# A change to a kernel

A Trainium2 kernel in raw Bass. Each change is traced through the code before it is run; then its result is given, and at the end why.

## The inputs

From the reference program:

~~~python
kernel_name = 'mk_conv_seq_d4_conv_nchw256_r4_bf6723'
~~~

The reference program's inputs, by name, type and shape:

~~~text
x: float32 [16, 64, 32, 32]
L0_conv_w_qkv: float32 [768, 64]
L0_conv_w_proj: float32 [64, 256]
L0_conv_b_proj: float32 [64]
L0_conv_g1: float32 [64]
L0_conv_beta1: float32 [64]
L0_conv_g2: float32 [64]
L0_conv_beta2: float32 [64]
L0_conv_w1: float32 [256, 64]
L0_conv_b1: float32 [256]
L0_conv_w2: float32 [64, 256]
L0_conv_b2: float32 [64]
L1_conv_w1: float32 [64, 64, 3, 3]
L1_conv_g1: float32 [64]
L1_conv_b1: float32 [64]
L1_conv_m1: float32 [64]
L1_conv_v1: float32 [64]
L1_conv_w2: float32 [64, 64, 3, 3]
L1_conv_g2: float32 [64]
L1_conv_b2: float32 [64]
L1_conv_m2: float32 [64]
L1_conv_v2: float32 [64]
L2_conv_weight: float32 [1, 64, 1, 1]
L2_conv_bias: float32 [1, 64, 1, 1]
L3_conv_ln_w: float32 [64]
L3_conv_ln_b: float32 [64]
L3_conv_W_in: float32 [256, 64]
L3_conv_conv_w: float32 [128, 4]
L3_conv_conv_b: float32 [128]
L3_conv_W_x: float32 [36, 128]
L3_conv_W_dt: float32 [128, 4]
L3_conv_b_dt: float32 [128]
L3_conv_A_log: float32 [128, 16]
L3_conv_Dp: float32 [128]
L3_conv_W_out: float32 [64, 128]
~~~

## The kernel

This version passes the check below. Parts that the changes do not touch are left out, as marked.

~~~python
from contextlib import ExitStack
import concourse.bass as bass
from concourse import mybir
ALU = mybir.AluOpType
ACT = mybir.ActivationFunctionType
F32 = mybir.dt.float32
BF16 = mybir.dt.bfloat16
AX_X = mybir.AxisListType.X
P = 128
NB, C, IMG = 16, 64, 32
S = IMG * IMG
HALF = S // 2
PAIRS = NB // 2
EPS = 1e-5
DMA = 16
HEADS, DH = 8, 32
INNER = HEADS * DH
GH = P // DH
GROUPS = HEADS // GH
SCALE = float(DH) ** -0.5
KB = S // P
FLIGHT = 4
def for_both_images(vector):
    return vector.rearrange("(a c o) -> a c o", a=1, o=1).broadcast_to([2, C, 1])
def layer_norm_phase(nc, sem, x_d, gain, shift, mean_m, out_d):
    with ExitStack() as ctx:
        sb = lambda name, shape, dt=F32: ctx.enter_context(nc.sbuf_tensor(name, shape, dt))
# ... lines 28 to 35 left out
        stats = [ctx.enter_context(nc.psum_tensor(f"ln_stats{u}", [P, S], F32)) for u in range(FLIGHT)]
# ... lines 37 to 44 left out
        ROUNDS = PAIRS // FLIGHT
        @block.sync
        def _(sp):
            def load(i, u):
                sp.wait_ge(xc_done, FLIGHT * i + u + 1)
                sp.dma_start(x[:, u, :], xv[bass.ds(FLIGHT * i + u, 1)].rearrange("a p s -> (a p) s")).then_inc(x_in[u // 2], DMA)
            sp.dma_start(mm[:], mean_m).then_inc(consts_in, DMA)
            for u in range(FLIGHT):
                load(0, u)
            for n, v in enumerate((gain, shift)):
                sp.dma_start(gb[:, n:n + 1], for_both_images(v)).then_inc(consts_in, DMA)
            with sp.Fori(1, ROUNDS) as i:
                for u in range(FLIGHT):
                    load(i, u)
# ... lines 59 to 99 left out
                    nc.vector.tensor_tensor(xc[:, u, :], x[:, u, :], stats[u][:], ALU.subtract).then_inc(xc_done, 1)
                for u in range(FLIGHT):
                    dve.wait_ge(rstd_done, FLIGHT * i + u + 1)
                    dve.wait_ge(xn_free, FLIGHT * i + u + 1)
                    nc.vector.tensor_tensor(xn[:, u, :], xc[:, u, :], rstd[:, u, :], ALU.mult).then_inc(xhat_done, 1)
                    dve.wait_ge(xhat_done, FLIGHT * i + u + 1 + FLIGHT)
                    nc.vector.tensor_scalar(xn[:, u, :], xn[:, u, :], gb[:, 0:1], gb[:, 1:2], ALU.mult, ALU.add).then_inc(xn_done, 1)
        @block.gpsimd
        def _(pool):
            pool.sem_inc(xn_free, FLIGHT)
            with pool.Fori(0, ROUNDS) as i:
                for u in range(FLIGHT):
                    pool.wait_ge(xn_done, FLIGHT * i + u + 1)
                    pool.dma_start(ov[bass.ds(FLIGHT * i + u, 1)].rearrange("a p s -> (a p) s"), xn[:, u, :])\
                        .then_inc(stored[u // 2], DMA)
                    if u % 2:
                        pool.wait_ge(stored[u // 2], 2 * (i + 1) * DMA)
                        pool.sem_inc(xn_free, 2)
def attention_phase(nc, sem, xn_d, wqkvT, ident_bf, attn_d):
    NG = NB * GROUPS
    STEPS = 2 * KB
    LATE = 3
    SUMMED = 5
    SLOTS = 3
    extra = {0: [("q", 0), ("k", 0)], 1: [("q", 1), ("k", 1), ("den", 1)], 4: [("turn", 1)], 6: [("v", 0), ("v", 1)],
             9: [("den", 0)], 12: [("turn", 0)]}
    MADE_AHEAD = ("q", "k", "v")
    def max_quad(s):
        return (0, STEPS - LATE + s) if s < LATE else (1, s - LATE)
    def executed(stage, kind, which, s):
        ahead = kind in MADE_AHEAD or (kind == "turn" and which == 0) or (kind == "max" and s >= LATE)
        if stage == "lead":
            return ahead
        if stage == "last":
            return not ahead
        return not (stage == "first" and kind == "den" and which == 1)
    def period_units(stage):
        found, at = [], 0
        for s in range(STEPS):
            plan = [("max", h) for h in (0, 1)] + extra.get(s, []) + [("max", h) for h in (2, 3)]
            for kind, which in plan:
                if executed(stage, kind, which, s):
                    found.append((s, kind, which, at % SLOTS))
                at += 1
        return found
    UNITS = {stage: period_units(stage) for stage in ("lead", "first", "mid", "last")}
    N_MAX = {stage: sum(u[1] == "max" for u in us) for stage, us in UNITS.items()}
    N_EXTRA = {stage: len(us) - N_MAX[stage] for stage, us in UNITS.items()}
    def stage_before(stage, grp):
        if stage == "first":
            return "lead"
        return "first" if isinstance(grp, int) and grp == 1 else "mid"
    def counted_before(n, grp):
        if isinstance(grp, int) and grp <= 0:
            return n["lead"] * (grp + 1)
        return n["lead"] + n["first"] + n["mid"] * (grp - 1)
    def unit_count(stage, grp, unit):
        is_max = unit[1] == "max"
        same = [u for u in UNITS[stage] if (u[1] == "max") == is_max]
        return counted_before(N_MAX if is_max else N_EXTRA, grp) + same.index(unit) + 1
    def unit_of(stage, kind, which, s=None):
        return next(u for u in UNITS[stage] if u[1:3] == (kind, which) and s in (None, u[0]))
    def same_bank_before(stage, grp, unit):
        at = UNITS[stage].index(unit)
        for u in reversed(UNITS[stage][:at]):
            if u[3] == unit[3]:
                return stage, grp, u
        if stage == "lead":
            return None
        was = stage_before(stage, grp)
        return was, grp - 1, [u for u in UNITS[was] if u[3] == unit[3]][-1]
    with ExitStack() as ctx:
        sb = lambda name, shape, dt=F32: ctx.enter_context(nc.sbuf_tensor(name, shape, dt))
        ps = lambda name, shape: ctx.enter_context(nc.psum_tensor(name, shape, F32))
        xn = sb("at_xn", [P, S])
        w = sb("at_w", [P, 3 * INNER])
        ident = sb("at_ident", [P, P], BF16)
        ones = sb("at_ones", [P, P])
        ones_bf = sb("at_ones_bf", [P, P], BF16)
        QT = sb("at_QT", [P, 2, S])
        KT = sb("at_KT", [P, 2, S])
        QH = sb("at_QH", [P, 2, S], BF16)
        KH = sb("at_KH", [P, 2, S], BF16)
        V = sb("at_V", [P, 2, KB, P])
        probs = sb("at_probs", [P, KB, GH, HALF])
        prob_sums = sb("at_prob_sums", [P, 2, GH, HALF])
        pmax = sb("at_pmax", [P, KB, GH, 2])
        negm = sb("at_negm", [P, KB, GH, DH], BF16)
        nrow = sb("at_nrow", [P, 2, HALF], BF16)
        lden = sb("at_lden", [P, HALF])
        rden = sb("at_rden", [P, HALF])
        att = sb("at_att", [P, 2, HALF])
        sc = ps("at_sc", [P, GH, HALF])
        ring = ps("at_ring", [P, SLOTS, HALF])
        O = ps("at_O", [P, HALF])
        names = ("consts_in", "consts_set", "xn_in", "max_ready", "max_done", "extra_ready", "extra_done", "cast_done",
                 "negm_done", "sc_ready", "exp_done", "pv_done", "pool_sums", "lden_done", "rden_done", "od_free")
        (consts_in, consts_set, xn_in, max_ready, max_done, extra_ready, extra_done, cast_done, negm_done, sc_ready,
         exp_done, pv_done, pool_sums, lden_done, rden_done, od_free) = (sem(f"at_{n}") for n in names)
        att_stored = [sem(f"at_att_stored{n}") for n in range(2)]
        block = ctx.enter_context(nc.Block())
        def hs(h):
            return slice(h * HALF, (h + 1) * HALF)
        def blk(k):
            return slice(k * P, (k + 1) * P)
        def head(h):
            return slice(h * DH, (h + 1) * DH)
        def first_groups(grp):
            return isinstance(grp, int) and grp <= 0
        def casts(grp, kind, which):
            return 4 * (grp + 1) + 2 * which + "qk".index(kind) + 1
        def image_loop(eng, period):
            period(0, 0, "first")
            period(1, 1, "mid")
            with eng.Fori(0, 2) as i:
                for g in range((NB // 2 - 1) * GROUPS):
                    period((NB // 2 - 1) * GROUPS * i + GROUPS + g, g % GROUPS, "mid")
            period(NG - 2, 0, "mid")
            period(NG - 1, 1, "last")
        @block.sync
        def _(sp):
# ... lines 221 to 223 left out
            def load_x(b):
                for rows in (slice(0, C), slice(C, P)):
                    sp.dma_start(xn[rows, :], xn_d[bass.ds(b, 1)].rearrange("a c s -> (a c) s")).then_inc(xn_in, DMA)
            def store(b, g, half):
                sp.wait_ge(od_free, 2 * (GROUPS * b + g) + half + 1)
                sp.dma_start(attn_d[bass.ds(b, 1), g * P:(g + 1) * P, hs(half)].rearrange("a c s -> (a c) s"),
                             att[:, half, :]).then_inc(att_stored[half], DMA)
            def image(b, stage):
                if stage != "first":
                    store(b - 1, 1, 1)
                if stage != "last":
                    at = "first" if stage == "first" else "mid"
                    sp.wait_ge(extra_ready, unit_count(at, GROUPS * b, unit_of(at, "v", 1)))
                    load_x(b + 1)
                store(b, 0, 0)
                store(b, 0, 1)
                store(b, 1, 0)
            load_x(0)
            image(0, "first")
            with sp.Fori(0, 2) as i:
                for n in range(NB // 2 - 1):
# ... lines 245 to 250 left out
        def _(pe):
            pe.wait_ge(consts_in, 3 * DMA)
            pe.wait_ge(consts_set, 3)
            def wait_for_bank(stage, grp, unit):
                before = same_bank_before(stage, grp, unit)
                if before:
                    pe.wait_ge(max_done if before[2][1] == "max" else extra_done, unit_count(*before))
                    if before[2][1] in "qk":
                        pe.wait_ge(cast_done, casts(before[1], *before[2][1:3]))
            def maxima(stage, grp, par, s, heads):
                later, quad = max_quad(s)
                if not executed(stage, "max", heads[0], s):
                    return
                p = par if later == 0 else 1 - par
                if quad == 0 and heads[0] == 0:
                    pe.wait_ge(cast_done, 4 * (grp + later) + 4)
                for h in heads:
                    unit = unit_of(stage, "max", h, s)
                    wait_for_bank(stage, grp, unit)
                    nc.tensor.matmul(ring[:, unit[3], :], QH[head(h), p, blk(quad // 2)], KH[head(h), p, hs(quad % 2)],
                                     start=True, stop=True).then_inc(max_ready, 1)
            def project(stage, grp, par, half):
                if not executed(stage, "q", half, 0):
                    return
                if half == 0 and par == 1:
                    pe.wait_ge(xn_in, (grp + 3) * DMA)
                units = [unit_of(stage, kind, half) for kind in "qk"]
                for n, unit in enumerate(units):
                    wait_for_bank(stage, grp, unit)
                    rows = slice(n * C, (n + 1) * C)
                    at = n * INNER + (1 - par) * P
                    nc.tensor.matmul(ring[:, unit[3], :], w[rows, at:at + P], xn[rows, hs(half)],
                                     start=True, stop=True).then_inc(extra_ready, 1)
            def values_projected(stage, grp, par):
                if not executed(stage, "v", 0, 6):
                    return
                units = [unit_of(stage, "v", n) for n in range(2)]
                for unit in units:
                    wait_for_bank(stage, grp, unit)
                at = 2 * INNER + (1 - par) * P
                for k in range(KB):
                    n = k % 2
                    rows = slice(n * C, (n + 1) * C)
                    m = nc.tensor.matmul(ring[:, units[n][3], blk(k // 2)], xn[rows, blk(k)], w[rows, at:at + P],
                                         start=True, stop=True)
                    if k >= KB - 2:
                        m.then_inc(extra_ready, 1)
            def turn(stage, grp, half):
                if not executed(stage, "turn", half, 0):
                    return
                unit = unit_of(stage, "turn", half)
                wait_for_bank(stage, grp, unit)
                pe.wait_ge(negm_done, 2 * (grp + 1 - half) + half + 1)
                for k in range(KB // 2):
                    m = nc.tensor.matmul(ring[:, unit[3], blk(k)], negm[:, half * KB // 2 + k, :, :].rearrange("p h d -> p (h d)"),
                                         ident[:], start=True, stop=True)
                m.then_inc(extra_ready, 1)
            def denominators(stage, grp, half):
                if not executed(stage, "den", half, 0):
                    return
                unit = unit_of(stage, "den", half)
                wait_for_bank(stage, grp, unit)
                pe.wait_ge(pool_sums, SUMMED * (2 * (grp - half) + half + 1))
                srcs = [probs[:, k, :, :] for k in range(SUMMED + 1, KB)] + [prob_sums[:, half, :, :]]
                for n, src in enumerate(srcs):
                    for h in range(GH):
                        m = nc.tensor.matmul(ring[head(h), unit[3], :], ones[:, head(h)], src[:, h, :],
                                             start=(n == 0), stop=(n == len(srcs) - 1))
                m.then_inc(extra_ready, 1)
            def scores(stage, grp, par, s):
                half, kb = divmod(s, KB)
                if kb == 0:
                    at = stage if half else stage_before(stage, grp)
                    pe.wait_ge(extra_done, unit_count(at, grp if half else grp - 1, unit_of(at, "turn", half)))
                for h in range(GH):
                    if h % 2 == 0 and not (stage == "first" and s == 0):
                        pe.wait_ge(exp_done, 2 * (STEPS * grp + s - 1) + h // 2 + 1)
                    nc.tensor.matmul(sc[:, h, :], KT[head(h), par, blk(kb)], QT[head(h), par, hs(half)], start=True, stop=False)
                    if h % 2:
                        for of in (h - 1, h):
                            row = slice(of * DH, of * DH + 1)
                            m = nc.tensor.matmul(sc[:, of, :], ones_bf[row, :], nrow[row, half, :], start=False, stop=True)
                        m.then_inc(sc_ready, 1)
            def values(grp, par, s):
                half, kb = divmod(s, KB)
                if kb == 0 and not (isinstance(grp, int) and grp == 0 and half == 0):
                    pe.wait_ge(od_free, 2 * grp + half)
                for h in range(GH):
                    m = nc.tensor.matmul(O[head(h), :], V[:, par, kb, head(h)], probs[:, kb, h, :],
                                         start=(kb == 0), stop=(kb == KB - 1))
                m.then_inc(pv_done, 1)
            def period(grp, par, stage):
                for s in range(STEPS):
                    if stage != "lead":
                        scores(stage, grp, par, s)
                    maxima(stage, grp, par, s, (0, 1))
                    if s < 2:
                        project(stage, grp, par, s)
                    if s % KB == 1 and stage != "lead":
                        denominators(stage, grp, 1 - s // KB)
                    if s == 4 or s == 12:
                        turn(stage, grp, 1 if s == 4 else 0)
                    if s == 6:
                        values_projected(stage, grp, par)
                    if stage != "lead":
                        if s == 0:
                            if stage != "first":
                                values(grp - 1, 1 - par, STEPS - 1)
                        elif s % KB == 2:
                            values(grp, par, s - 2)
                            values(grp, par, s - 1)
                        elif s % KB != 1:
                            values(grp, par, s - 1)
                    maxima(stage, grp, par, s, (2, 3))
                if stage == "last":
                    pe.wait_ge(exp_done, 2 * STEPS * NG)
                    values(grp, par, STEPS - 1)
                    D = ring[:, 0, :]
                    pe.wait_ge(max_done, counted_before(N_MAX, grp) + N_MAX["last"])
                    pe.wait_ge(extra_done, counted_before(N_EXTRA, grp) + N_EXTRA["last"])
                    pe.wait_ge(pool_sums, SUMMED * 2 * NG)
                    srcs = [probs[:, k, :, :] for k in range(SUMMED + 1, KB)] + [prob_sums[:, 1, :, :]]
                    for n, src in enumerate(srcs):
                        for h in range(GH):
                            m = nc.tensor.matmul(D[head(h), :], ones[:, head(h)], src[:, h, :],
                                                 start=(n == 0), stop=(n == len(srcs) - 1))
                    m.then_inc(extra_ready, 1)
            pe.wait_ge(xn_in, 2 * DMA)
            period(-1, 1, "lead")
            image_loop(pe, period)
        @block.scalar
        def _(act):
            nc.scalar.preload_act_table_set("natural_log_exp_and_others")
            def take(stage, grp, unit, to, func=ACT.Copy):
                act.wait_ge(extra_ready, unit_count(stage, grp, unit))
                nc.scalar.activation(to, ring[:, unit[3], :], func).then_inc(extra_done, 1)
            def reciprocal(count):
                act.wait_ge(extra_done, count)
                nc.scalar.activation(rden[:], lden[:], ACT.Exp, scale=-1.0).then_inc(rden_done, 1)
            def period(grp, par, stage):
                for s in range(STEPS):
                    half, kb = divmod(s, KB)
                    if stage != "lead":
                        if not (stage == "first" and half == 0):
                            act.wait_ge(pv_done, STEPS * grp + s - KB + 1)
                            if kb <= SUMMED:
                                act.wait_ge(pool_sums, SUMMED * (2 * grp + half - 1) + max(kb, 1))
                        for pair in range(2):
                            act.wait_ge(sc_ready, 2 * (STEPS * grp + s) + pair + 1)
                            two = slice(2 * pair, 2 * pair + 2)
                            nc.scalar.activation(probs[:, kb, two, :].rearrange("p h q -> p (h q)"),
                                                 sc[:, two, :].rearrange("p h q -> p (h q)"), ACT.Exp,
                                                 scale=SCALE).then_inc(exp_done, 1)
                    for kind, which in extra.get(s, []):
                        if not executed(stage, kind, which, s):
                            continue
                        unit = unit_of(stage, kind, which)
                        if kind in "qk":
                            take(stage, grp, unit, {"q": QT, "k": KT}[kind][:, 1 - par, hs(which)])
                        elif kind == "v":
                            if which == 0 and stage != "lead" and stage != "first":
                                act.wait_ge(pv_done, STEPS * grp)
                            take(stage, grp, unit, V[:, 1 - par, which::2, :])
                        elif kind == "turn":
                            take(stage, grp, unit, nrow[:, which, :])
                        else:
                            if not (stage == "first"):
                                act.wait_ge(rden_done, 2 * (grp - which) + which)
                            take(stage, grp, unit, lden[:], ACT.Ln)
                            if not (stage == "first"):
                                act.wait_ge(od_free, 2 * (grp - which) + which)
                            reciprocal(unit_count(stage, grp, unit))
                if stage == "last":
                    count = counted_before(N_EXTRA, grp) + N_EXTRA["last"] + 1
                    act.wait_ge(extra_ready, count)
                    act.wait_ge(rden_done, 2 * NG - 1)
                    nc.scalar.activation(lden[:], ring[:, 0, :], ACT.Ln).then_inc(extra_done, 1)
                    act.wait_ge(od_free, 2 * NG - 1)
                    reciprocal(count)
            period(-1, 1, "lead")
            image_loop(act, period)
        @block.vector
        def _(dve):
# ... lines 434 to 436 left out
            dve.wait_ge(consts_set, 3)
            def reduce(stage, grp, s, heads):
                if not executed(stage, "max", heads[0], s):
                    return
                _, quad = max_quad(s)
                for h in heads:
                    unit = unit_of(stage, "max", h, s)
                    dve.wait_ge(max_ready, unit_count(stage, grp, unit))
                    nc.vector.tensor_reduce(pmax[:, quad // 2, h, quad % 2:quad % 2 + 1], ring[:, unit[3], :], AX_X, ALU.max,
                                            negate=True).then_inc(max_done, 1)
            def combine(stage, grp, s, half):
                if not executed(stage, "turn", half, s):
                    return
                dve.wait_ge(max_done, unit_count(stage, grp, unit_of(stage, "max", 3, s)))
                four = slice(half * KB // 2, (half + 1) * KB // 2)
                nc.vector.tensor_reduce(negm[:, four, :, 0], pmax[:, four, :, :], AX_X, ALU.min).then_inc(negm_done, 1)
            def cast(stage, grp, par, which):
                if not executed(stage, "q", which, which):
                    return
                for kind, to in (("q", QH), ("k", KH)):
                    unit = unit_of(stage, kind, which)
                    dve.wait_ge(extra_done, unit_count(stage, grp, unit))
                    nc.vector.tensor_copy(to[:, 1 - par, hs(which)], ring[:, unit[3], :]).then_inc(cast_done, 1)
            def normalise(grp, half):
                dve.wait_ge(rden_done, 2 * grp + half + 1)
                dve.wait_ge(pv_done, STEPS * grp + KB * (half + 1))
                if not (isinstance(grp, int) and grp == 0):
                    dve.wait_ge(att_stored[half], grp * DMA)
                nc.vector.tensor_tensor(att[:, half, :], rden[:], O[:], ALU.mult).then_inc(od_free, 1)
            def period(grp, par, stage):
                for s in range(STEPS):
                    if s == 2 and stage not in ("lead", "first"):
                        normalise(grp - 1, 1)
                    if s == KB + 2 and stage != "lead":
                        normalise(grp, 0)
                    reduce(stage, grp, s, (0, 1))
                    if s < 2:
                        cast(stage, grp, par, s)
                    reduce(stage, grp, s, (2, 3))
                    if s == LATE - 1:
                        combine(stage, grp, s, 1)
                    if s == LATE + KB - 1:
                        combine(stage, grp, s, 0)
                if stage == "last":
                    normalise(grp, 1)
            period(-1, 1, "lead")
            image_loop(dve, period)
        @block.gpsimd
        def _(pool):
            def period(grp, par, stage):
                for half in range(2):
                    for k in range(1, SUMMED + 1):
                        pool.wait_ge(exp_done, 2 * (STEPS * grp + KB * half + k) + 2)
                        if k > 1:
                            pool.wait_ge(pool_sums, SUMMED * (2 * grp + half) + k - 1)
                        before = probs[:, 0, :, :] if k == 1 else prob_sums[:, half, :, :]
                        nc.gpsimd.tensor_tensor(prob_sums[:, half, :, :], before, probs[:, k, :, :], ALU.add).then_inc(pool_sums, 1)
            image_loop(pool, period)
def feed_forward_conv_phase(nc, sem, attn_d, x_d, wpT, b_proj, g2, beta2, w1T, b1, w2T, b2, mean_m,
                            c1, bn1, c2, bn2, out_d, total):
    ROUNDS = PAIRS // 2
    FF = w1T.shape[1]
    M = FF // P
    PADDED = IMG + 2
    KH = 3
    with ExitStack() as ctx:
        sb = lambda name, shape, dt=F32: ctx.enter_context(nc.sbuf_tensor(name, shape, dt))
# ... lines 504 to 526 left out
        A = [ctx.enter_context(nc.psum_tensor(f"fc_A{u}", [P, S], F32)) for u in range(2)]
        B = [ctx.enter_context(nc.psum_tensor(f"fc_B{u}", [P, S], F32)) for u in range(2)]
# ... lines 529 to 543 left out
        N_MATRICES, N_VECTORS = 1 + 2 + 2 * 3, M + len(vectors)
        def hs(h):
            return slice(h * HALF, (h + 1) * HALF)
        def first(t, u, b):
            return t[0:C, u, b, 1:1 + IMG, 1:1 + IMG]
        def second(t, u, b):
            return t[C:P, u, b, 1:1 + IMG, 0:IMG]
        def lines(h):
            return slice(h * IMG // 2, (h + 1) * IMG // 2)
        def rows(b):
            return slice(b * C, (b + 1) * C)
        def img(t):
            return t.rearrange("p (r c) -> p r c", c=IMG)
        def passes(eng, a_pass):
            with eng.Fori(0, ROUNDS - 1) as i:
                a_pass((i, 0), (i, 1))
                a_pass((i, 1), (i + 1, 0))
            a_pass((ROUNDS - 1, 0), (ROUNDS - 1, 1))
            a_pass((ROUNDS - 1, 1), None)
# ... lines 563 to 566 left out
            def load(i, u):
                sp.wait_ge(y_done, 2 * i + u + 1)
                sp.wait_ge(proj_done, 2 * i + u + 1)
                for b in range(2):
                    for g in range(GROUPS):
                        sp.dma_start(att[:, u, b, g, :], av[bass.ds(2 * i + u, 1), b, g].rearrange("a q s -> (a q) s"))\
                            .then_inc(in_sem[u], DMA)
                sp.dma_start(x[:, u, :], xv[bass.ds(2 * i + u, 1)].rearrange("a p s -> (a p) s")).then_inc(in_sem[u], DMA)
# ... lines 575 to 590 left out
            def statistics(dst, src, u, done):
                for h in range(2):
                    m = nc.tensor.matmul(dst[u][:, hs(h)], mm[:], src[:, u, hs(h)], start=True, stop=True)
                m.then_inc(done, 1)
            def conv(dst, src, n, u, h):
                for t in range(2 * KH):
                    y0, x0 = h * IMG // 2 + t % KH, 2 * (t // KH)
                    for b in range(2):
                        m = nc.tensor.matmul(dst[u][rows(b), hs(h)], cw[:, n, t, :],
                                             src[:, u, b, y0:y0 + IMG // 2, x0:x0 + IMG],
                                             start=(t == 0), stop=(t == 2 * KH - 1))
                return m
            def project(i, u):
                pe.wait_ge(in_sem[u], (i + 1) * (2 * GROUPS + 1) * DMA)
                pe.wait_ge(c1_done, 4 * i + 2 * u + 2)
                for h in range(2):
                    for g in range(GROUPS):
                        for b in range(2):
                            m = nc.tensor.matmul(A[u][rows(b), hs(h)], wp[:, g, :], att[:, u, b, g, hs(h)],
                                                 start=(g == 0), stop=(g == GROUPS - 1))
                m.then_inc(proj_done, 1)
            def means(i, u):
                pe.wait_ge(y_done, 2 * i + u + 3)
                statistics(B, y, u, mean_done)
            def variances(i, u):
                pe.wait_ge(sq_done, 2 * i + u + 1)
                statistics(A, sq, u, var_done)
            def hidden(i, u):
                pe.wait_ge(yn_done, 2 * i + u + 1)
                for t in range(2 * M):
                    dst = (B, A)[t % 2]
                    if t > 1:
                        pe.wait_ge(relu_done, (2 * i + u) * 2 * M + t - 1)
                    for h in range(2):
                        m = nc.tensor.matmul(dst[u][:, hs(h)], w1[:, t // M, (t % M) * P:(t % M + 1) * P], yn[:, u, hs(h)],
                                             start=True, stop=True)
                    m.then_inc(ff1_done, 1)
            def second_layer(i, u):
                pe.wait_ge(relu_done, (2 * i + u + 1) * 2 * M)
                for h in range(2):
                    for m in range(M):
                        for b in range(2):
                            k = nc.tensor.matmul(B[u][rows(b), hs(h)], w2[:, m, :], hid[:, u, b, m, hs(h)],
                                                 start=(m == 0), stop=(m == M - 1))
                k.then_inc(ff2_done, 1)
# ... lines 636 to 662 left out
        def _(act):
# ... lines 664 to 672 left out
            def squares(i, u):
                act.wait_ge(yc_done, 2 * i + u + 1)
                nc.scalar.activation(sq[:, u, :], yc[:, u, :], ACT.Square).then_inc(sq_done, 1)
            def deviations_and_hidden(i, u):
                act.wait_ge(var_done, 2 * i + u + 1)
                nc.scalar.activation(rstd[:, u, :], A[u][:], ACT.Ln, bias=eps[:]).then_inc(ln_done, 1)
                act.wait_ge(ln_done, 2 * i + u + 1)
                nc.scalar.activation(rstd[:, u, :], rstd[:, u, :], ACT.Exp, scale=-0.5).then_inc(rstd_done, 1)
                for t in range(2 * M):
                    act.wait_ge(ff1_done, (2 * i + u) * 2 * M + t + 1)
                    nc.scalar.activation(hid[:, u, t // M, t % M, :], (B, A)[t % 2][u][:], ACT.Relu,
                                         bias=b1c[:, t % M:t % M + 1]).then_inc(relu_done, 1)
            def pad(i, u):
                act.wait_ge(y2_done, 2 * i + u + 1)
                for b in range(2):
                    m = nc.scalar.activation(first(pad1, u, b), img(y2[rows(b), u, :]), ACT.Copy)
                m.then_inc(pad1_first, 1)
            def relu_conv1(i, u, h):
                act.wait_ge(conv1_done, 4 * i + 2 * u + h + 1)
                for b in range(2):
                    m = nc.scalar.activation(first(pad2, u, b)[:, lines(h), :], img(A[u][rows(b), :])[:, lines(h), :],
                                             ACT.Relu, bias=bn[rows(b), 2:3], scale=bn[rows(b), 1:2])
                m.then_inc(c1_done, 1)
# ... lines 696 to 714 left out
        def _(dve):
# ... lines 716 to 732 left out
            def add_x(i, u):
                dve.wait_ge(proj_done, 2 * i + u + 3)
                nc.vector.scalar_tensor_tensor(out=y[:, u, :], in0=A[u][:], scalar=cols[:, 0:1], in1=x[:, u, :],
                                               op0=ALU.add, op1=ALU.add).then_inc(y_done, 1)
            def centre(i, u):
                dve.wait_ge(mean_done, 2 * i + u + 1)
                nc.vector.tensor_tensor(yc[:, u, :], y[:, u, :], B[u][:], ALU.subtract).then_inc(yc_done, 1)
            def scale(i, u):
                dve.wait_ge(rstd_done, 2 * i + u + 1)
                nc.vector.tensor_tensor(yn[:, u, :], yc[:, u, :], rstd[:, u, :], ALU.mult).then_inc(xhat_done, 1)
                dve.wait_ge(xhat_done, 2 * i + u + 1)
                nc.vector.tensor_scalar(yn[:, u, :], yn[:, u, :], cols[:, 1:2], cols[:, 2:3], ALU.mult, ALU.add)\
                    .then_inc(yn_done, 1)
            def add_y(i, u):
                dve.wait_ge(ff2_done, 2 * i + u + 1)
                nc.vector.scalar_tensor_tensor(out=y2[:, u, :], in0=B[u][:], scalar=cols[:, 3:4],
                                               in1=y[:, u, :], op0=ALU.add, op1=ALU.add).then_inc(y2_done, 1)
                dve.wait_ge(y2_done, 2 * i + u + 1)
                for b in range(2):
                    m = nc.vector.tensor_copy(second(pad1, u, b), img(y2[rows(b), u, :]))
                m.then_inc(pad1_second, 1)
            def copy_conv1(i, u, h):
                dve.wait_ge(c1_done, 4 * i + 2 * u + h + 5)
                for b in range(2):
                    m = nc.vector.tensor_copy(second(pad2, u, b)[:, lines(h), :], first(pad2, u, b)[:, lines(h), :])
                m.then_inc(pad2_second, 1)
            def a_pass(back, front):
# ... lines 760 to 794 left out
def whitening_phase(nc, sem, x_d, total, pair_m, mask_m, ident_m, centred, wm):
    NC, ITERATIONS = 16, 5
    ROUNDS = PAIRS // 2
    with ExitStack() as ctx:
        sb = lambda name, shape, dt=F32: ctx.enter_context(nc.sbuf_tensor(name, shape, dt))
# ... lines 800 to 814 left out
        turned = [ctx.enter_context(nc.psum_tensor(f"wh_turned{u}", [P, S], F32)) for u in range(2)]
        product = [ctx.enter_context(nc.psum_tensor(f"wh_product{u}", [P, P], F32)) for u in range(2)]
        small = ctx.enter_context(nc.psum_tensor("wh_small", [P, P], F32))
# ... lines 818 to 824 left out
        def _(sp):
            sp.dma_start(pm[:], pair_m).then_inc(consts_in, DMA)
            sp.dma_start(mask[:], mask_m).then_inc(consts_in, DMA)
            sp.dma_start(ident[:], ident_m).then_inc(consts_in, DMA)
            with sp.Fori(0, ROUNDS) as i:
                for u in range(2):
                    sp.wait_ge(xc_done, 2 * i + u + 1)
                    sp.dma_start(x[:, u, :], xv[bass.ds(2 * i + u, 1)].rearrange("a p s -> (a p) s")).then_inc(x_in[u], DMA)
# ... lines 833 to 851 left out
            def product_of(a, b, after, n=P):
                pe.wait_ge(dve_step, after)
                nc.tensor.matmul(small[:, 0:n], a, b, start=True, stop=True).then_inc(pe_step, 1)
# ... lines 855 to 928 left out
def whiten_norm_phase(nc, sem, x, wm, weight, bias, ln_w, ln_b, mean_m, xw_d, xn_d):
    ROUNDS = PAIRS // FLIGHT
    with ExitStack() as ctx:
        sb = lambda name, shape, dt=F32: ctx.enter_context(nc.sbuf_tensor(name, shape, dt))
# ... lines 933 to 940 left out
        bank = [ctx.enter_context(nc.psum_tensor(f"wn_bank{u}", [P, S], F32)) for u in range(FLIGHT)]
# ... lines 942 to 950 left out
        def _(sp):
            for n, v in enumerate((weight, bias, ln_w, ln_b)):
                sp.dma_start(cols[:, n:n + 1], for_both_images(v)).then_inc(consts_in, DMA)
            sp.dma_start(mm[:], mean_m).then_inc(consts_in, DMA)
            for dst in (xw_d, xn_d):
                sp.dma_start(dst[NB], x[0:C, 0, :]).then_inc(filled, DMA)
            sp.wait_ge(filled, 2 * DMA)
        @block.tensor
        def _(pe):
            pe.wait_ge(consts_in, 5 * DMA)
            with pe.Fori(0, ROUNDS) as i:
                for n, (src, done) in enumerate(((x, white_done), (xw, mean_done), (sq, var_done))):
                    for u in range(FLIGHT):
                        if n == 0:
                            pe.wait_ge(ln_done, FLIGHT * i + u + 1)
                        elif n == 1:
                            pe.wait_ge(xw_done, FLIGHT * i + u + 1)
                        else:
# ... lines 969 to 1008 left out
        def _(pool):
            pool.sem_inc(free, FLIGHT)
            with pool.Fori(0, ROUNDS) as i:
                for u in range(FLIGHT):
                    pool.wait_ge(xn_done, FLIGHT * i + u + 1)
                    for dst, src in ((xw_d, xw), (xn_d, xn)):
                        pool.dma_start(view(dst)[bass.ds(FLIGHT * i + u, 1)].rearrange("a p s -> (a p) s"), src[:, u, :])\
                            .then_inc(stored[u // 2], DMA)
                    if u % 2:
                        pool.wait_ge(stored[u // 2], 4 * (i + 1) * DMA)
                        pool.sem_inc(free, 2)
def state_space_phase(nc, sem, xn_d, xw_d, w_inT, conv_w, conv_b, w_xT, w_dtT, b_dt, a_log, d_p, w_outT,
                      select_m, ident_m, rows_d, out_d):
    DI, KC = conv_w.shape
    N = a_log.shape[1]
    R = w_dtT.shape[0]
    assert DI == P and 2 * N == 32
    DEPTH = 4
    SLOTS = 8
    B_LEAD = 6
    assert N % DEPTH == 0 and N % SLOTS == 0
    with ExitStack() as ctx:
        sb = lambda name, shape, dt=F32: ctx.enter_context(nc.sbuf_tensor(name, shape, dt))
        ps = lambda name: ctx.enter_context(nc.psum_tensor(name, [P, S], F32))
# ... lines 1033 to 1065 left out
        (cleared, consts_in, a_exp, a_set, xn_in, xw_in, aux_ready, pre_done, plain_ready, plain_done, diag_done, taps_ready, taps_done, u_done, w_in_done, gate_done, hi_done, rest_done,
         mid_done, low_done, abs_done, exp_done, soft_done, relu_done, delta_done, du_done, brow_done, rows_out, c_ready,
         first_half_done, decay_done, drive_done, state_done, seen_done, y_ready, y_step, out_ready, res_done, stored, dt_done) = (
            sem(f"ss_{n}") for n in (
                "cleared", "consts_in", "a_exp", "a_set", "xn_in", "xw_in", "aux_ready", "pre_done", "plain_ready", "plain_done", "diag_done", "taps_ready", "taps_done",
                "u_done", "w_in_done",
                "gate_done", "hi_done", "rest_done", "mid_done", "low_done", "abs_done", "exp_done", "soft_done",
                "relu_done", "delta_done", "du_done", "brow_done", "rows_out", "c_ready", "first_half_done", "decay_done", "drive_done",
                "state_done", "seen_done", "y_ready", "y_step", "out_ready", "res_done", "stored", "dt_done"))
        b_in = [sem(f"ss_b_in{n}") for n in range(SLOTS)]
        block = ctx.enter_context(nc.Block())
        def hs(h):
            return slice(h * HALF, (h + 1) * HALF)
        TURN = 3
        LEAD = DEPTH - 2
        AT_X, AT_CONV, AT_Z, AT_BC, AT_REST, AT_MID, AT_DT, AT_LOW, AT_DELTA = 6, 6, 8, 9, 10, 11, 12, 12, 13
        def loop_steps(b, par):
            return [(b, par, n) for n in range(TURN, N)] + [(b + 1, 1 - par, n) for n in range(TURN)]
        def ahead(b, par, n, k):
            return (b, par, n + k) if n + k < N else (b + 1, 1 - par, n + k - N)
        @block.sync
        def _(sp):
            def load(dst, src, b, done):
                sp.dma_start(dst, src[bass.ds(b, 1)].rearrange("a c s -> (a c) s")).then_inc(done, DMA)
            sp.sem_inc(stored, DMA)
            sp.sem_inc(rows_out, DMA)
            def load_x(b):
                load(xn[0:C, KC - 1:], xn_d, b, xn_in)
                load(xn[C:P, KC - 2:KC - 2 + S], xn_d, b, xn_in)
# ... lines 1095 to 1107 left out
            def store(b):
                sp.wait_ge(res_done, b + 2)
                sp.dma_start(out_d[bass.ds(b, 1)].rearrange("a c s -> (a c) s"), res[:]).then_inc(stored, DMA)
            def write_rows(b, par):
                sp.wait_ge(brow_done, b + 1)
                sp.dma_start(rows_d[par], brow[:, par, :]).then_inc(rows_out, DMA)
            def spread_b(b, par, n):
                if n == 0:
                    sp.wait_ge(rows_out, (b + 2) * DMA)
                if isinstance(b, int) and b == 0:
                    if n >= SLOTS:
                        sp.wait_ge(drive_done, n - SLOTS + 1 + DEPTH)
                else:
                    sp.wait_ge(drive_done, b * N + n - SLOTS + 1 + DEPTH)
                sp.dma_start(bsb[:, n % SLOTS, :], rows_d[par, n:n + 1, :].broadcast_to([P, S])).then_inc(b_in[n % SLOTS], DMA)
            def step(b, par, n):
                if n == AT_REST:
                    write_rows(b + 1, 1 - par)
                spread_b(*ahead(b, par, n, B_LEAD))
                if n == TURN:
                    sp.wait_ge(gate_done, b + 1)
                    load_x(b + 1)
            def between(b, par):
                store(b)
                load(xw[:, 1 - par, :], xw_d, b + 1, xw_in)
# ... lines 1133 to 1149 left out
        def _(pe):
# ... lines 1151 to 1159 left out
            def unit(b, par, k):
                if k == 0:
                    pe.wait_ge(xn_in, (b + 1) * 2 * DMA)
                    if not isinstance(b, int):
                        pe.wait_ge(res_done, b)
                        pe.wait_ge(relu_done, b)
                    for h in range(2):
                        for k in range(KC // 2):
                            m = nc.tensor.matmul(aux[:, hs(h)], w_taps[:, k, :], xn[:, h * HALF + 2 * k:(h + 1) * HALF + 2 * k],
                                                 start=(k == 0), stop=(k == KC // 2 - 1))
                elif k == 1:
                    pe.wait_ge(pre_done, b + 1)
                    for h in range(2):
                        m = nc.tensor.matmul(aux[:, hs(h)], w_in[0:C, DI:2 * DI], xn[0:C, KC - 1 + h * HALF:KC - 1 + (h + 1) * HALF],
                                             start=True, stop=True)
                elif k == 2:
                    pe.wait_ge(gate_done, b + 1)
                    pe.wait_ge(u_done, b + 1)
# ... lines 1178 to 1186 left out
            pe.sem_inc(y_ready, DEPTH)
            def spread(dst, first, b, par, n):
                for h in range(2):
                    m = nc.tensor.matmul(dst[:, hs(h)], select[:, first + n, :], bc[0:3 * 2 * N, par, hs(h)],
                                         start=True, stop=True)
                return m
            def add_state(b, par, n):
                pe.wait_ge(seen_done, b * N + n + 2)
                if n == 0:
                    pe.wait_ge(y_step, b + 1)
                    for h in range(2):
                        nc.tensor.matmul(Y[:, hs(h)], diag[:, KC, :], u_in[:, par, hs(h)], start=True, stop=False)
                for h in range(2):
                    m = nc.tensor.matmul(Y[:, hs(h)], ident[:], seen[:, n % DEPTH, hs(h)], start=False, stop=(n == N - 1))
                m.then_inc(y_ready, 1)
            def step(b, par, n):
                if n == 0:
                    pe.wait_ge(low_done, b + 1)
                pe.wait_ge(seen_done, b * N + n + 1)
                spread(Cp, N, b, par, n).then_inc(c_ready, 1)
                for at, k in ((AT_X, 0), (AT_Z, 1), (AT_BC, 2), (AT_DT, 3)):
                    if n == at:
                        unit(b + 1, 1 - par, k)
# ... lines 1210 to 1232 left out
        def _(act):
            def take_x(b):
                act.wait_ge(aux_ready, 4 * b + 1)
                nc.scalar.activation(pre[:], aux[:], ACT.Identity, bias=cols[:, 0:1]).then_inc(pre_done, 1)
            def gates(b, par):
                act.wait_ge(aux_ready, 4 * b + 2)
                nc.scalar.activation(gate[:, par, :], aux[:], ACT.Silu).then_inc(gate_done, 1)
                act.wait_ge(pre_done, b + 1)
                nc.scalar.activation(u_in[:, par, :], pre[:], ACT.Silu).then_inc(u_done, 1)
                nc.scalar.preload_act_table_set("natural_log_exp_and_others")
            def take_dt(b, par):
                act.wait_ge(aux_ready, 4 * b + 3)
                nc.scalar.activation(bc[0:2 * N, par, :], aux[0:2 * N, :], ACT.Copy).then_inc(hi_done, 1)
                nc.scalar.activation(dt[2 * N:2 * N + R, :], aux[2 * N:2 * N + R, :], ACT.Copy).then_inc(dt_done, 1)
            def take_b(b, par):
                act.wait_ge(rest_done, b + 1)
                act.wait_ge(rows_out, b * DMA)
                nc.scalar.activation(brow[:, par, :], aux[0:N, :], ACT.Copy).then_inc(brow_done, 1)
            def middles(b, par):
                act.wait_ge(rest_done, b + 1)
                nc.scalar.activation(bc_mid[:], bc_rest[:], ACT.Copy).then_inc(mid_done, 1)
                nc.scalar.activation(bc[2 * N:4 * N, par, :], bc_rest[:], ACT.Copy).then_inc(mid_done, 1)
            def softplus(b):
                act.wait_ge(aux_ready, 4 * b + 4)
                if not isinstance(b, int):
                    act.wait_ge(delta_done, b)
                nc.scalar.activation(soft[0][:], aux[:], ACT.Abs, bias=cols[:, 1:2]).then_inc(abs_done, 1)
                nc.scalar.activation(lin[:], aux[:], ACT.Relu, bias=cols[:, 1:2]).then_inc(relu_done, 1)
                act.wait_ge(abs_done, b + 1)
                nc.scalar.activation(soft[0][:], soft[0][:], ACT.Exp, scale=-1.0).then_inc(exp_done, 1)
                act.wait_ge(exp_done, b + 1)
                nc.scalar.activation(soft[1][:], soft[0][:], ACT.Ln, bias=1.0).then_inc(soft_done, 1)
            act.wait_ge(plain_ready, 1)
# ... lines 1266 to 1281 left out
            def take_out(b):
                act.wait_ge(out_ready, b + 1)
                act.wait_ge(stored, (b + 1) * DMA)
                nc.scalar.activation(res[:], aux[0:C, :], ACT.Copy).then_inc(res_done, 1)
            def make_decay(b, par, n):
                if n == 0:
                    act.wait_ge(delta_done, b + 1)
                for h in range(2):
                    if not (isinstance(b, int) and b == 0 and n == 0):
                        if h == 0:
                            act.wait_ge(first_half_done, b * N + n)
                        else:
                            act.wait_ge(state_done, b * N + n + DEPTH)
                    nc.scalar.activation(decay[:, hs(h)], delta[:, par, hs(h)], ACT.Exp, scale=a_neg[:, n:n + 1])\
                        .then_inc(decay_done, 1)
# ... lines 1297 to 1330 left out
            def take_rest(b, par):
                dve.wait_ge(hi_done, b + 1)
                nc.vector.tensor_tensor(bc_rest[:], aux[0:2 * N, :], bc[0:2 * N, par, :], ALU.subtract).then_inc(rest_done, 1)
# ... lines 1334 to 1336 left out
            def scan(b, par, n):
                dve.wait_ge(drive_done, b * N + n + 1 + DEPTH)
                now = state[:, n % 2, :]
                dve.wait_ge(decay_done, 2 * (b * N + n) + 1)
                nc.vector.tensor_tensor_scan(now[:, hs(0)], decay[:, hs(0)], drive[:, n % DEPTH, hs(0)], 0.0,
                                             ALU.mult, ALU.add).then_inc(first_half_done, 1)
                dve.wait_ge(first_half_done, b * N + n + 1)
                dve.wait_ge(decay_done, 2 * (b * N + n) + 2)
                nc.vector.tensor_tensor_scan(now[:, hs(1)], decay[:, hs(1)], drive[:, n % DEPTH, hs(1)], now[:, HALF - 1:HALF],
                                             ALU.mult, ALU.add).then_inc(state_done, 1)
            def see(b, par, n):
                dve.wait_ge(state_done, b * N + n + 1 + DEPTH)
                dve.wait_ge(c_ready, b * N + n + 1)
                dve.wait_ge(y_ready, b * N + n + 1)
                nc.vector.tensor_tensor(seen[:, n % DEPTH, :], state[:, n % 2, :], Cp[:], ALU.mult).then_inc(seen_done, 1)
            def finish(b, par, n):
                if n == 0:
                    dve.wait_ge(y_ready, (b + 1) * N + DEPTH)
                    nc.vector.tensor_tensor(yv[:], gate[:, par, :], Y[:], ALU.mult).then_inc(y_step, 1)
            def prepare(b, par, n):
                if n == AT_REST:
                    take_rest(b, par)
# ... lines 1359 to 1374 left out
            def make_drive(b, par, n):
                if n == 0:
                    pool.wait_ge(du_done, b + 1)
                pool.wait_ge(b_in[n % SLOTS], (N // SLOTS * b + n // SLOTS + 1) * DMA)
                pool.wait_ge(state_done, b * N + n + 1)
                nc.gpsimd.tensor_tensor(drive[:, n % DEPTH, :], du[:, par, :], bsb[:, n % SLOTS, :], ALU.mult).then_inc(drive_done, 1)
            def low(b, par):
                pool.wait_ge(mid_done, 2 * b + 2)
                nc.gpsimd.tensor_tensor(bc[4 * N:6 * N, par, :], bc_rest[:], bc_mid[:], ALU.subtract).then_inc(low_done, 1)
                pool.wait_ge(low_done, b + 1)
            def make_du(b, par):
                pool.wait_ge(soft_done, b + 1)
                pool.wait_ge(relu_done, b + 1)
                nc.gpsimd.tensor_tensor(delta[:, par, :], lin[:], soft[1][:], ALU.add).then_inc(delta_done, 1)
                pool.wait_ge(delta_done, b + 1)
                pool.wait_ge(u_done, b + 1)
                nc.gpsimd.tensor_tensor(du[:, par, :], delta[:, par, :], u_in[:, par, :], ALU.mult).then_inc(du_done, 1)
            def step(b, par, n):
                make_drive(*ahead(b, par, n, LEAD))
# ... lines 1394 to 1409 left out
def conv_transformer_ssm(nc, a, out):
    with ExitStack() as ctx:
        def sem(name):
            return ctx.enter_context(nc.semaphore(name))
        def scratch(name, shape):
            return nc.dram_tensor(name, shape, F32, kind="Internal").ap()
# ... lines 1416 to 1421 left out
        total = ctx.enter_context(nc.sbuf_tensor("total", [P, 1], F32))
        wm = ctx.enter_context(nc.sbuf_tensor("wm", [P, P], F32))
# ... lines 1424 to 1430 left out
        with nc.sbuf_tensor("x_centred", [P, PAIRS, S], F32) as centred:
# ... lines 1432 to 1437 left out
def kernel(**inputs):
# ... lines 1439 to 1456 left out
    arrays["select_m"] = np.repeat(np.tile(np.eye(32), (3, 1))[:, :, None], P, axis=2).astype(ml_dtypes.bfloat16)
    nc = bacc.Bacc("TRN2", target_bir_lowering=False, num_devices=1)
    sent, args = {}, {}
    for name, v in arrays.items():
        v = np.ascontiguousarray(v)
        sent[f"in_{name}"] = v
        args[name] = nc.dram_tensor(f"in_{name}", v.shape, mybir.dt.from_np(v.dtype), kind="ExternalInput").ap()
    out = nc.dram_tensor("out", (NB, C, IMG, IMG), F32, kind="ExternalOutput").ap()
# ... lines 1465 to 1468 left out
~~~

## The check

Each version is built for the chip and then run in the instruction-level simulator with its race detector on. The run must end, and the outputs must be finite and agree with the reference within bounds. A version can fail by a data race, a semaphore race, a deadlock, NaN or inf, wrong values, a read of memory that it has not written, or a refusal by the build. The simulator fills memory that was never written with NaN and refuses most reads of bytes that still belong to an earlier tile.

## Change 1, to the kernel above

~~~diff
--- before.py
+++ after.py
@@ -317,12 +317,12 @@
                         m = nc.tensor.matmul(ring[head(h), unit[3], :], ones[:, head(h)], src[:, h, :],
                                              start=(n == 0), stop=(n == len(srcs) - 1))
                 m.then_inc(extra_ready, 1)
-            def scores(stage, grp, par, s):
+            def scores(stage, grp, par, s, heads):
                 half, kb = divmod(s, KB)
-                if kb == 0:
+                if kb == 0 and heads[0] == 0:
                     at = stage if half else stage_before(stage, grp)
                     pe.wait_ge(extra_done, unit_count(at, grp if half else grp - 1, unit_of(at, "turn", half)))
-                for h in range(GH):
+                for h in heads:
                     if h % 2 == 0 and not (stage == "first" and s == 0):
                         pe.wait_ge(exp_done, 2 * (STEPS * grp + s - 1) + h // 2 + 1)
                     nc.tensor.matmul(sc[:, h, :], KT[head(h), par, blk(kb)], QT[head(h), par, hs(half)], start=True, stop=False)
@@ -342,7 +342,18 @@
             def period(grp, par, stage):
                 for s in range(STEPS):
                     if stage != "lead":
-                        scores(stage, grp, par, s)
+                        scores(stage, grp, par, s, (0, 1))
+                        if not (stage == "first" and s == 0) and s % KB != 1:
+                            pe.wait_ge(exp_done, 2 * (STEPS * grp + s))
+                        if s == 0:
+                            if stage != "first":
+                                values(grp - 1, 1 - par, STEPS - 1)
+                        elif s % KB == 2:
+                            values(grp, par, s - 2)
+                            values(grp, par, s - 1)
+                        elif s % KB != 1:
+                            values(grp, par, s - 1)
+                        scores(stage, grp, par, s, (2, 3))
                     maxima(stage, grp, par, s, (0, 1))
                     if s < 2:
                         project(stage, grp, par, s)
@@ -352,15 +363,6 @@
                         turn(stage, grp, 1 if s == 4 else 0)
                     if s == 6:
                         values_projected(stage, grp, par)
-                    if stage != "lead":
-                        if s == 0:
-                            if stage != "first":
-                                values(grp - 1, 1 - par, STEPS - 1)
-                        elif s % KB == 2:
-                            values(grp, par, s - 2)
-                            values(grp, par, s - 1)
-                        elif s % KB != 1:
-                            values(grp, par, s - 1)
                     maxima(stage, grp, par, s, (2, 3))
                 if stage == "last":
                     pe.wait_ge(exp_done, 2 * STEPS * NG)
~~~

### Trace

1. The hunks in order.
 - `scores` gains `heads`. The `turn` wait on `extra_done` now needs `heads[0] == 0`, and the loop is `for h in heads`. It touches `sc`, `exp_done`, `sc_ready`.
 - `period` on the tensor queue issues scores for (0, 1), a new `exp_done` wait, the `values` calls, then scores for (2, 3), all before the maxima. It touches `O`, `probs`, `V`, `pv_done`, `od_free`.
 - The old `values` block between `values_projected` and `maxima(..., (2, 3))` goes away. No wait stood in that block itself.

2. Constants: S=1024, HALF=512, KB=8, STEPS=16, GH=4. `sc` holds four 2 KiB banks, one per head; `O` has its own bank.

3. Is every head still scored, with its negated maximum? For heads (0, 1), h=1 is odd and runs `for of in (h - 1, h)`, closing heads 0 and 1, then increments `sc_ready`. For (2, 3), h=3 does the same. That is two increments per step, matching `2 * (STEPS * grp + s) + pair + 1`. The `turn` wait is passed before heads 2 and 3 on the same queue, so dropping it there removes nothing.

4. Is `probs` complete when `values` reads it? Formerly the head-2 wait, `2 * (STEPS * grp + s - 1) + 1 + 1`, came first. The new wait `2 * (STEPS * grp + s)` is the same number.
 - grp=0, s=2: count 4; steps 0 and 1 have both pairs done, and values 0 and 1 run.
 - grp=5, s=0: count 160, both pairs of step 15 of group 4 done; `values(4, ..., 15)` reads slot 7.
 - s=9: no `values`, no new wait; the head-2 wait still precedes `denominators`.
 - s=0 of "first": neither wait nor values.
 - The last step 15 keeps its final `exp_done` wait.

5. Can the new wait hang? Exponentials of step s-1 need both `sc_ready` counts of s-1, issued in the preceding step, `pv_done >= 16*grp + s - 8`, and early pool sums. Values only up to step s-9 are needed, and those lie well behind on the tensor queue. Extras of step s-1 follow its exponentials, so the count does not depend on them.

6. Can `od_free`, now ahead of pair (2, 3) and the maxima, close a cycle? At s=2, `values(grp, par, 0)` waits for `2 * grp`, given by `normalise(grp - 1, 1)`. That call opens vector step 2, before `reduce` of step 2, so the delayed maxima are not needed. It waits for:
 - `pv_done >= 16*grp`, whose last matmul went out at tensor step 0;
 - `rden_done >= 2*grp`, from the den 1 extra at scalar step 1, whose matmuls are issued at tensor step 1;
 - `att_stored[1]`, whose earlier store needs an older `od_free`.
 Vector steps 0 and 1 also need q and k taken at scalar steps 0 and 1; both steps have all their scores issued. No edge reaches step 2's heads 2 and 3.

7. The other half: at s=10 the wait is `2 * grp + 1`, from `normalise(grp, 0)` at the head of vector step 10. It needs `pv_done >= 16*grp + 8`, reached by values 7 at tensor step 8, and den 0, issued at tensor step 9 and taken at scalar step 9. The den matmuls need five pool sums of half 0, built from exponentials 0 to 5. This closes too.

8. Could the moved accumulation disturb `sc` or `O`? `scores` writes banks 0 and 1 while the scalar engine may still read 2 and 3; `values` writes only `O`. The Trainium skill's PSUM page puts the `first_mm` clearing per bank and quadrant, so the four `O[head(h), :]` groups stay apart, and `sc` has its own banks. Heads 2 and 3 still wait for pair 1's exponential before overwriting.

9. Do `V` and the ring keep their ordering? `V[:, par]` was taken at scalar step 6 of the preceding period; `scores` at kb=0 waits for `turn` 0, at step 12 there, later on that queue. Overwriting V waits for `pv_done >= 16*grp`. Ring units keep their relative order: maxima, extras, maxima, so `same_bank_before` still describes the queue. In the lead period none of the moved code runs.

10. Semaphores: `exp_done` is incremented only by the scalar exponentials and `pv_done` only by the last of four value matmuls. The new wait adds no incrementer or clear.

11. Weighing: no fault was met. The riskiest new access is the early read of `probs` in `values`, closed by `pe.wait_ge(exp_done, 2 * (STEPS * grp + s))`; the riskiest wait is `od_free` at s=2, closed by `normalise` preceding that step's `reduce`. The forecast is a pass.

Verdict before the run: it passes the check (chance of passing: 94 in 100).

### Result

The version passed the check. It also gave the right result on a Trainium2 chip.

## Why change 1 passed

A near version deadlocked:

~~~text
DeadlockException: Deadlock detected!
simulate(): machine quiescent with 30 timeline(s) still parked — deadlock:
  core 0 I-12585: parked on SemWait { wait: SyncWait { sync_type: semaphore, id: 124, ant_name: Some("at_sc_ready"), wait_mode: sem_ge_imm, wait_value: Some(2), wait_reg: None }, receive_overhead_ns: 8 }
  core 0 I-17608: parked on SemWait { wait: SyncWait { sync_type: semaphore, id: 118, ant_name: Some("at_max_ready"), wait_mode: sem_ge_imm, wait_value: Some(54), wait_reg: None }, receive_overhead_ns: 7 }
[cut]
~~~

From that version to this one:

~~~diff
--- before.py
+++ after.py
@@ -137,5 +137,5 @@
         found, at = [], 0
         for s in range(STEPS):
-            plan = extra.get(s, []) + [("max", h) for h in range(GH)]
+            plan = [("max", h) for h in (0, 1)] + extra.get(s, []) + [("max", h) for h in (2, 3)]
             for kind, which in plan:
                 if executed(stage, kind, which, s):
@@ -344,4 +344,16 @@
                     if stage != "lead":
                         scores(stage, grp, par, s, (0, 1))
+                        if not (stage == "first" and s == 0) and s % KB != 1:
+                            pe.wait_ge(exp_done, 2 * (STEPS * grp + s))
+                        if s == 0:
+                            if stage != "first":
+                                values(grp - 1, 1 - par, STEPS - 1)
+                        elif s % KB == 2:
+                            values(grp, par, s - 2)
+                            values(grp, par, s - 1)
+                        elif s % KB != 1:
+                            values(grp, par, s - 1)
+                        scores(stage, grp, par, s, (2, 3))
+                    maxima(stage, grp, par, s, (0, 1))
                     if s < 2:
                         project(stage, grp, par, s)
@@ -352,16 +364,4 @@
                     if s == 6:
                         values_projected(stage, grp, par)
-                    if stage != "lead":
-                        if s == 0:
-                            if stage != "first":
-                                values(grp - 1, 1 - par, STEPS - 1)
-                        elif s % KB == 2:
-                            values(grp, par, s - 2)
-                            values(grp, par, s - 1)
-                        elif s % KB != 1:
-                            values(grp, par, s - 1)
-                    maxima(stage, grp, par, s, (0, 1))
-                    if stage != "lead":
-                        scores(stage, grp, par, s, (2, 3))
                     maxima(stage, grp, par, s, (2, 3))
                 if stage == "last":
~~~

The easiest place to break is the gap between the two halves of `scores`. The scalar queue runs both exponentials of a step before that step's extras, so nothing the tensor queue waits on before heads 2 and 3 may need those extras. `scores(stage, grp, par, s, (2, 3))` keeps this by standing ahead of every ring wait. The waits left in the gap, `exp_done` for step s-1 and `od_free`, are met from earlier work.

The near version issued `maxima(stage, grp, par, s, (0, 1))` before heads 2 and 3, with extras first in `plan`. In group 0, step 0, the slots are q 0, k 1, max 0 in 2, max 1 in 0. Max 1 waits for q's `extra_done` (value 8: the lead gives 7, and q is the next extra). Scalar takes q only after pair 1, which needs `sc_ready` 2: the message's wait. The lead gives 52 maxima, so 54 is head 1 of that step, never issued: the other wait. The tensor wait is not printed, but the code fixes it.

Here the slots run max 0, max 1, q 2, k 0, max 1, max 2. Only the last max waits for q, after both pairs. The deciding rule, in-order queues with blocking waits, comes from the code and the message.

The trace in hindsight. The forecast was right. Steps 5 to 7 decided it: the waits now between the score halves need only work that does not depend on that step's heads 2 and 3, such as earlier exponentials, values and normalisations. Recounted: 160 for group 5 step 0, `16*grp + s - 8`, `2 * grp` and `2 * grp + 1` all agree. Step 5 leaves a gap: exponentials of step s-1 also queue behind the extras of step s-2, which it does not mention; their matmuls were issued two tensor steps earlier, so it closes. Step 9 keeps the ring order but does not say that the last max of step 0 waits for q's `extra_done`, the edge that would close a cycle if it stood ahead of heads 2 and 3. The pass settles the `od_free` doubts in steps 6 and 7 for the checker, and the chip run gave the right result.

To carry over. When a score group is split around other tensor work, check that no wait placed between the halves needs an instruction that another queue runs only after consuming the second half; include ring-slot reuse waits, recounted from the slot plan.
